# A change to a kernel

A Trainium2 kernel in raw Bass. Each change is traced through the code before it is run; then its result is given, and at the end why.

## The inputs

The reference program's inputs, by name, type and shape:

~~~text
x: float32 [32, 128, 512]
ctx_2048: float32 [32, 128, 512]
L0_attn_Wq: float32 [512, 512]
L0_attn_Wk: float32 [512, 512]
L0_attn_Wv: float32 [512, 512]
L0_attn_Wo: float32 [512, 512]
L0_xattn_gamma: float32 []
L0_ffn_w1: float32 [2048, 512]
L0_ffn_b1: float32 [2048]
L0_ffn_ln_g: float32 [2048]
L0_ffn_ln_b: float32 [2048]
L0_ffn_w2: float32 [512, 2048]
L0_ffn_b2: float32 [512]
~~~

## The kernel

This version passes the check below. Parts that the changes do not touch are left out, as marked.

~~~python
from contextlib import ExitStack
import concourse.bass as bass
import numpy as np
from concourse import mybir
F32 = mybir.dt.float32
F32R = mybir.dt.float32r
BF16 = mybir.dt.bfloat16
ALU = mybir.AluOpType
ACT = mybir.ActivationFunctionType
AX = mybir.AxisListType
P = 128
S = 128
D = 512
KC = D // P
NH = 16
DH = D // NH
HPC = P // DH
XH = 8
XD = S // XH
F = 2048
FC = F // P
EPS = 1e-5
# ... lines 23 to 28 left out
ROUND = 12582912.0
def rows(ap, b, n=P):
    return ap[bass.ds(b * n, n), :]
def later(b):
    return not (isinstance(b, int) and b == 0)
def pipeline(eng, NB, depth, step, also=None):
    for t in range(depth + 1):
        step(t, lambda k: k <= t)
        if also:
            also(t)
    with eng.Fori(depth + 1, NB) as t:
        step(t, lambda k: True)
    for t in range(NB, NB + depth):
        step(t, lambda k: t - k < NB)
def self_attention(nc, NB, t_in, scratch):
    with ExitStack() as ctx:
        def sb(name, shape, dt=F32):
            return ctx.enter_context(nc.sbuf_tensor("a_" + name, shape, dt))
        def sem(name):
            return ctx.enter_context(nc.semaphore("a_" + name))
# ... lines 49 to 53 left out
        ident = sb("ident", [P, P])
        ident_b = sb("ident_b", [P, P], BF16)
# ... lines 56 to 74 left out
        rden = sb("rden", [P, NH])
# ... lines 76 to 82 left out
        neg_half = sb("neg_half", [P, 1])
        rstd = sb("rstd", [P, 1])
        x1 = sb("x1", [P, D])
# ... lines 86 to 90 left out
        bank = [ctx.enter_context(nc.psum_tensor(f"a_bank{i}", [P, D], F32)) for i in range(8)]
# ... lines 92 to 96 left out
        pool_const = sem("pool_const")
# ... lines 98 to 132 left out
        pool_passed = sem("pool_passed")
        dve_passed = sem("dve_passed")
        CONSTS = 4 + HPC
# ... lines 136 to 254 left out
        def _(act):
# ... lines 256 to 287 left out
            def exponentials(b, g):
                act.wait_ge(sub_done, 4 * b + 2 * g + 2)
                act.activation(prob[:, 8 * g:8 * g + 8, :], prob[:, 8 * g:8 * g + 8, :], ACT.Exp,
                               scale=float(1.0 / np.sqrt(np.float32(DH)))).then_inc(exp_done, 1)
# ... lines 292 to 320 left out
        def _(dve):
# ... lines 322 to 358 left out
            def residual(b):
                dve.wait_ge(out_done, b + 1)
                dve.wait_ge(x_ld, 16 * b + 16)
                if later(b):
                    dve.wait_ge(x1_done, b)
                dve.tensor_tensor(x1_sum[:, :], v_ps[:, :], x[:, :], ALU.add).then_inc(sum_done, 1)
# ... lines 365 to 385 left out
            def normalise(b, g):
                av = (o_ps, bank[0])[g]
                a3 = av[:, 0:8 * (DH + 1)].rearrange("p (h d) -> p h d", h=8)
                dve.wait_ge(av_done, 2 * b + 1 + g)
                dve.reciprocal(rden[:, 8 * g:8 * g + 8], a3[:, :, DH]).then_inc(rden_done, 1)
                dve.wait_ge(rden_done, 2 * b + 2 + g)
                if later(b):
                    dve.wait_ge(oT_done, b)
                dve.tensor_tensor(o[:, 8 * g:8 * g + 8, :], a3[:, :, 0:DH],
                                  rden[:, 8 * g:8 * g + 8].unsqueeze(2).broadcast_to([P, 8, DH]),
                                  ALU.mult).then_inc(o_done, 1)
# ... lines 397 to 449 left out
            def transpose(b, src, dst, ready, at):
                pe.wait_ge(ready, at)
                for c in range(KC):
                    last = pe.transpose(dst[:, c * P:(c + 1) * P], src[:, c * P:(c + 1) * P], ident[:, :])
                last.then_inc(tr_done, 1)
# ... lines 455 to 535 left out
def cross_attention(nc, NB, t_in, scratch, ffn_stage, ffn_abs):
# ... lines 537 to 547 left out
    with ExitStack() as ctx:
        def sb(name, shape, dt=F32):
            return ctx.enter_context(nc.sbuf_tensor("b_" + name, shape, dt))
        def sem(name):
            return ctx.enter_context(nc.semaphore("b_" + name))
        xs = [[sb(f"xs{p}{g}", [ROWS, XG, D], BF16) for g in range(2)] for p in range(2)]
        cs = [[sb(f"cs{p}{g}", [ROWS, XG, D], BF16) for g in range(2)] for p in range(2)]
        ident = sb("ident", [P, P])
# ... lines 556 to 566 left out
        rden = sb("rden", [P, XH * D // P])
# ... lines 568 to 589 left out
        pool_passed = sem("pool_passed")
# ... lines 591 to 730 left out
        def _(act):
            def copy_heads(b, g, first=False):
# ... lines 733 to 735 left out
                act.activation(heads[g][:, :], av_ps[g][:, :], ACT.Copy).then_inc(heads_done, 1)
            def negate_max(b, g, first=False):
# ... lines 738 to 740 left out
                act.activation(neg_max[g][:, :], m_ps[MT][0:XG * KC, 0:P], ACT.Copy, scale=-1.0).then_inc(
                    neg_done, 1)
            def step(t, first, second=False, last=False):
                for n in range(XH):
                    for j in range(XG):
# ... lines 746 to 749 left out
                        act.activation(prob[u % 8][:, :], e_ps[E_BANK[u]][:, :], ACT.Exp, scale=0.25).then_inc(
# ... lines 751 to 766 left out
        def _(dve):
# ... lines 768 to 773 left out
            def reciprocals(b, first=False):
# ... lines 775 to 779 left out
                dve.tensor_scalar(rden[:, :], rcp[:, :], gamma[:, 0:1], None, ALU.mult).then_inc(rden_done, 1)
# ... lines 781 to 785 left out
            def step(s, p, first, second, last):
                t = 2 * s + p
                for n in range(XH):
# ... lines 789 to 793 left out
                    if last and n in (0, XH - 1):
                        m = min(n, 1)
                        dve.wait_ge(ffn_ld[m], 16 * KC)
                        for c in range(KC):
                            dve.tensor_reduce(ffn_abs[:, m, c:c + 1], ffn_stage[m][:, c * F:(c + 1) * F], AX.X,
                                              ALU.add, apply_absolute_value=True).then_inc(ffn_sums, 1)
# ... lines 800 to 806 left out
        def _(pe):
# ... lines 808 to 820 left out
            def transpose_max(s, p, g, beside=None):
# ... lines 822 to 824 left out
                pe.transpose(m_ps[MT][0:XG * KC, 0:P], smax[g][:, :], ident[:, :]).then_inc(mt_done, 1)
# ... lines 826 to 837 left out
            def step(s, p, first, second, last):
                t = 2 * s + p
                for n in range(XH):
# ... lines 841 to 859 left out
                    elif not first:
# ... lines 861 to 868 left out
                    transpose_max(0, 0, 0, beside=18)
            pe.wait_ge(ones_done, 6)
            pairs(pe, pair)
# ... lines 872 to 877 stand in the diff
        def sem(name):
            return ctx.enter_context(nc.semaphore("c_" + name))
        w1 = sb("w1", [P, KC, F], BF16)
        w2 = sb("w2", [P, FC, D], BF16)
        w_sum = sb("w_sum", [P, 2])
# ... lines 883 to 890 stand in the diff
        neg_half = sb("neg_half", [P, 1])
        magic = sb("magic", [P, 1])
# ... lines 893 to 926 stand in the diff
        dn_rms = sb("dn_rms", [P, 1])
        dn_top = sb("dn_top", [P, 1])
# ... lines 929 to 951 stand in the diff
        w_scaled = sem("w_scaled")
        w_clipped = sem("w_clipped")
        w_done = sem("w_done")
        up_ld = sem("up_ld")
        heads_scaled = sem("heads_scaled")
        x2_sum_done = sem("x2_sum_done")
        up_stat = sem("up_stat")
# ... lines 959 to 1011 stand in the diff
                        sp.wait_ge(x2_sum_done, t)
                    src = scratch["heads"][bass.ds(t * (2 * P), 2 * P), :].rearrange(
                        "(h r) q -> h r q", r=2 * XD)[:, 0:XD, :]
                    sp.dma_start(head[:, :], src).then_inc(up_ld, 16)
# ... lines 1016 to 1021 stand in the diff
                if on(5):
# ... lines 1023 to 1156 stand in the diff
                    if g == 0 and later(b):
# ... lines 1158 to 1187 stand in the diff
                dve.tensor_reduce(w_sum[:, m:m + 1], w_abs[:, m, :], AX.X, ALU.add).then_inc(w_red, 1)
                dve.wait_ge(w_tot, m + 1)
                dve.tensor_scalar(w_mean[:, m:m + 1], y_ps[:, m:m + 1], 1.0 / (D * F), EPS, ALU.mult,
                                  ALU.max).then_inc(w_red, 1)
                dve.wait_ge(w_red, 3 * m + 2)
                dve.reciprocal(w_scale[:, m:m + 1], w_mean[:, m:m + 1]).then_inc(w_red, 1)
            def clip(m, c):
                part = stage[m][:, c * F:(c + 1) * F]
                dve.wait_ge(w_scaled, KC * m + c + 1)
                dve.tensor_scalar(part, part, ROUND - 1.0, ROUND + 1.0, ALU.max, ALU.min).then_inc(w_clipped, 1)
            def scales(top, inv, q, dq, big, rms, m, s, b):
                dve.tensor_scalar(top, big, rms, 1e-5, ALU.mult, ALU.max).then_inc(s, 1)
                dve.wait_ge(s, 4 * b + 1)
                dve.reciprocal(inv, top).then_inc(s, 1)
# ... lines 1202 to 1288 stand in the diff
                dve.wait_ge(xq_done, 2 * b + 1)
# ... lines 1290 to 1359 stand in the diff
                if t < 2:
                    for c in range(KC):
                        clip(t, c)
            pipeline(dve, NB, 6, step, also=matrices)
        @block.tensor
        def _(pe):
            pe.wait_ge(const_ld, 16 * CONSTS)
            for m in range(2):
                pe.wait_ge(w_red, 3 * m + 1)
                pe.matmul(y_ps[:, m:m + 1], ones[:, :], w_sum[:, m:m + 1], start=True, stop=True).then_inc(w_tot, 1)
            def transpose_h(b, g):
                pe.wait_ge(hq_done, b + 1)
                if later(b):
                    pe.wait_ge(hqT_done, 2 * b - 1 + g)
                for c in range(8):
                    at = (8 * g + c) * P
                    last = pe.transpose(hqT_ps[g][:, c * P:(c + 1) * P], hq[:, at:at + P], ident_b[:, :])
                last.then_inc(hqT_tr, 1)
# ... lines 1378 to 1420 stand in the diff
    x1 = dram("scratch_x1", [NB * P, D])
    x2 = dram("scratch_x2", [NB * P, D])
# ... lines 1423 to 1425 left out
    rden = dram("scratch_rden", [NB * XH, D])
    per_part = rden.rearrange("r (c q) -> (r c) q", q=XH * D // P)
    self_attention(nc, NB, t_in, {"x1": x1, "x_part": x_part, "c_part": c_part})
    with ExitStack() as ctx:
        stage = [ctx.enter_context(nc.sbuf_tensor(f"stage{m}", [P, KC * F], F32)) for m in range(2)]
        w_abs = ctx.enter_context(nc.sbuf_tensor("w_abs", [P, 2, KC], F32))
        cross_attention(nc, NB, t_in, {"x_part": x_part, "c_part": c_part, "heads": heads, "rden": per_part},
                        stage, w_abs)
        feed_forward(nc, NB, t_in, {"heads": heads, "rden": rden, "x1": x1, "x2": x2}, stage, w_abs, out)
def tables():
# ... lines 1436 to 1440 left out
    return {
        "cos": np.repeat(cos, 2, axis=1).astype(np.float32),
        "sin": np.stack([-sin, sin], axis=-1).reshape(S, DH).astype(np.float32),
        "ident": np.eye(P, dtype=np.float32),
        "ident_b": bf16(np.eye(P)),
# ... lines 1446 to 1448 left out
def kernel(**inputs):
# ... lines 1450 to 1452 left out
    x, ctx = a["x"], a["ctx_2048"]
    NB = x.shape[0]
# ... lines 1455 to 1469 left out
    t_in = {k[3:]: nc.dram_tensor(k, v.shape, mybir.dt.from_np(v.dtype), kind="ExternalInput").ap()
            for k, v in arrays.items()}
    for k in ("ident_b", "mask"):
        t_in[k] = t_in[k].bitcast(BF16)
# ... lines 1474 to 1477 left out
~~~

## The check

Each version is built for the chip and then run in the instruction-level simulator with its race detector on. The run must end, and the outputs must be finite and agree with the reference within bounds. A version can fail by a data race, a semaphore race, a deadlock, NaN or inf, wrong values, a read of memory that it has not written, or a refusal by the build. The simulator fills memory that was never written with NaN and refuses most reads of bytes that still belong to an earlier tile.

## Change 1, to the kernel above

~~~diff
--- before.py
+++ after.py
@@ -872,6 +872,8 @@
             products(NB // 2 - 1, 1, XH - 1)
 def feed_forward(nc, NB, t_in, scratch, stage, w_abs, out):
     N1 = F // D
+    B1_ROWS = 3
+    LAG = 4
     with ExitStack() as ctx:
         def sb(name, shape, dt=F32):
             return ctx.enter_context(nc.sbuf_tensor("c_" + name, shape, dt))
@@ -883,8 +885,11 @@
         w_mean = sb("w_mean", [P, 2])
         w_scale = sb("w_scale", [P, 2])
         ones = sb("ones", [P, P])
+        ident = sb("ident", [P, P])
         ident_b = sb("ident_b", [P, P], BF16)
-        b1 = sb("b1", [P, F])
+        b1_in = sb("b1_in", [1, F])
+        b1_lo = sb("b1_lo", [1, F], F32R)
+        b1_rows = sb("b1_rows", [B1_ROWS, F], F32R)
         ln_g = sb("ln_g", [P, F])
         ln_b = sb("ln_b", [P, F])
         b2 = sb("b2", [P, D])
@@ -893,34 +898,36 @@
         head = sb("head", [P, D])
         rden = sb("rden", [P, D])
         x1 = sb("x1", [P, D])
+        x2_head = sb("x2_head", [P, D])
         x2_sum = sb("x2_sum", [P, D])
         x2 = sb("x2", [P, D])
-        square = sb("square", [P, D])
         up_bn = sb("up_bn", [P, 6])
         up_mv = sb("up_mv", [P, 2])
         up_var = sb("up_var", [P, 1])
         up_rstd = sb("up_rstd", [P, 1])
-        up_ss = sb("up_ss", [P, 1])
         up_max = sb("up_max", [P, 1])
+        up_ratio = sb("up_ratio", [P, 1])
         up_ms = sb("up_ms", [P, 1])
         up_rms = sb("up_rms", [P, 1])
         up_top = sb("up_top", [P, 1])
         up_inv = sb("up_inv", [P, 1])
         up_q = sb("up_q", [P, 1])
-        up_dq = sb("up_dq", [P, 1])
+        up_dq = sb("up_dq", [P, LAG])
+        up_dq_move = sb("up_dq_move", [P, LAG])
+        up_undq = sb("up_undq", [P, 1])
+        up_undq_part = sb("up_undq_part", [P, B1_ROWS], F32R)
+        undqT = sb("undqT", [B1_ROWS, P], F32R)
         xq_f = sb("xq_f", [P, D])
         xq = sb("xq", [P, D], BF16)
         xqT = sb("xqT", [P, KC, P], BF16)
-        h_up = sb("h_up", [P, F])
         h_act = sb("h_act", [P, F])
-        mid_bn = sb("mid_bn", [P, N1, 6])
-        mid_mv = sb("mid_mv", [P, 2])
+        square = sb("square", [P, F])
+        mid_sum = sb("mid_sum", [P, 1])
+        mid_neg = sb("mid_neg", [P, 1])
+        mid_ss = sb("mid_ss", [P, 1])
         mid_var = sb("mid_var", [P, 1])
         mid_rstd = sb("mid_rstd", [P, 1])
-        mid_bias = sb("mid_bias", [P, 1])
-        h_norm = sb("h_norm", [P, F])
         h_ln = sb("h_ln", [P, F])
-        h_square = sb("h_square", [P, F])
         dn_ss = sb("dn_ss", [P, 1])
         dn_max = sb("dn_max", [P, 1])
         dn_ms = sb("dn_ms", [P, 1])
@@ -929,23 +936,27 @@
         dn_inv = sb("dn_inv", [P, 1])
         dn_q = sb("dn_q", [P, 1])
         dn_dq = sb("dn_dq", [P, 1])
-        hq_f = sb("hq_f", [P, F])
         hq = sb("hq", [P, F], BF16)
         hqT = sb("hqT", [P, FC, P], BF16)
         x2_again = sb("x2_again", [P, D])
-        y = sb("y", [P, D])
+        x2_b2 = sb("x2_b2", [P, D])
         y_sum = sb("y_sum", [P, D])
         dn_bn = sb("dn_bn", [P, 6])
         dn_mv = sb("dn_mv", [P, 2])
         dn_var = sb("dn_var", [P, 1])
         dn_rstd = sb("dn_rstd", [P, 1])
         result = sb("result", [P, D])
-        h_ps = [ctx.enter_context(nc.psum_tensor(f"c_h{i}", [P, D], F32)) for i in range(N1)]
-        xqT_ps = ctx.enter_context(nc.psum_tensor("c_xqT_ps", [P, 2 * D], BF16))
+        h_ps = ctx.enter_context(nc.psum_tensor("c_h", [P, N1, D], F32))
+        xqT_ps = ctx.enter_context(nc.psum_tensor("c_xqT_ps", [P, D], F32))
         hqT_ps = [ctx.enter_context(nc.psum_tensor(f"c_hqT_ps{i}", [P, 2 * D], BF16)) for i in range(2)]
         y_ps = ctx.enter_context(nc.psum_tensor("c_y_ps", [P, D], F32))
+        xqT_half = xqT_ps[:, 0:D // 2].bitcast(BF16)
+        undqT_ps = xqT_ps[0:B1_ROWS, D // 2:D // 2 + P]
         const_ld = sem("const_ld")
         vector_ld = sem("vector_ld")
+        b1_ld = sem("b1_ld")
+        b1_split = sem("b1_split")
+        b1_rows_ld = sem("b1_rows_ld")
         pool_const = sem("pool_const")
         w_red = sem("w_red")
         w_tot = sem("w_tot")
@@ -959,53 +970,57 @@
         up_rstd_done = sem("up_rstd_done")
         x2_done = sem("x2_done")
         x2_st = sem("x2_st")
-        up_ss_done = sem("up_ss_done")
         up_max_done = sem("up_max_done")
-        up_ms_done = sem("up_ms_done")
         up_rms_done = sem("up_rms_done")
         up_scales = sem("up_scales")
+        undq_done = sem("undq_done")
+        dq_taken = sem("dq_taken")
+        dq_moved = sem("dq_moved")
         xq_done = sem("xq_done")
         xqT_tr = sem("xqT_tr")
+        undqT_tr = sem("undqT_tr")
         xqT_done = sem("xqT_done")
         h_done = sem("h_done")
-        h_up_done = sem("h_up_done")
         silu_done = sem("silu_done")
         gelu_done = sem("gelu_done")
-        mid_stat = sem("mid_stat")
+        mid_neg_done = sem("mid_neg_done")
+        mid_ss_done = sem("mid_ss_done")
         mid_rstd_done = sem("mid_rstd_done")
-        mid_bias_done = sem("mid_bias_done")
-        norm_done = sem("norm_done")
         gain_done = sem("gain_done")
         h_ln_done = sem("h_ln_done")
         dn_ss_done = sem("dn_ss_done")
         dn_max_done = sem("dn_max_done")
-        dn_ms_done = sem("dn_ms_done")
         dn_rms_done = sem("dn_rms_done")
         dn_scales = sem("dn_scales")
-        hq_f_done = sem("hq_f_done")
+        rounded = sem("rounded")
         hq_done = sem("hq_done")
         hqT_tr = sem("hqT_tr")
         hqT_done = sem("hqT_done")
         y_ps_done = sem("y_ps_done")
-        y_done = sem("y_done")
         x2_again_ld = sem("x2_again_ld")
+        x2_b2_done = sem("x2_b2_done")
         y_sum_done = sem("y_sum_done")
         dn_stat = sem("dn_stat")
         dn_rstd_done = sem("dn_rstd_done")
         result_done = sem("result_done")
         out_st = sem("out_st")
         dve_passed = sem("dve_passed")
-        CONSTS = 2
-        VECTORS = 4
+        pool_passed = sem("pool_passed")
+        CONSTS = 3
+        VECTORS = 3
         block = ctx.enter_context(nc.Block())
         @block.sync
         def _(sp):
-            for c, d in ((ones[:, :], t_in["ones"]), (ident_b[:, :], t_in["ident_b"])):
+            for c, d in ((ones[:, :], t_in["ones"]), (ident_b[:, :], t_in["ident_b"]), (ident[:, :], t_in["ident"])):
                 sp.dma_start(c, d).then_inc(const_ld, 16)
+            sp.dma_start(b1_in[:, :], t_in["b1"].unsqueeze(0)).then_inc(b1_ld, 16)
             def vectors(t):
                 if t == 0:
-                    for c, v in ((b1, "b1"), (ln_g, "ln_g"), (ln_b, "ln_b"), (b2, "b2")):
+                    for c, v in ((ln_g, "ln_g"), (ln_b, "ln_b"), (b2, "b2")):
                         sp.dma_start(c[:, :], t_in[v].partition_broadcast(P)).then_inc(vector_ld, 16)
+                    sp.wait_ge(b1_split, 2)
+                    sp.dma_start(b1_rows[1:2, :].bitcast(F32), b1_lo[:, :].bitcast(F32)).then_inc(b1_rows_ld, 16)
+                    sp.dma_start(b1_rows[2:3, :].bitcast(F32), b1_rows[0:1, :].bitcast(F32)).then_inc(b1_rows_ld, 16)
             def step(t, on):
                 if on(0):
                     if later(t):
@@ -1016,6 +1031,9 @@
                     src = scratch["rden"][bass.ds(t * XH, XH), :].unsqueeze(1).broadcast_to([XH, XD, D])
                     sp.dma_start(rden[:, :], src).then_inc(up_ld, 16)
                     sp.dma_start(x1[:, :], rows(scratch["x1"], t)).then_inc(up_ld, 16)
+                if on(7):
+                    sp.wait_ge(result_done, t - 6)
+                    sp.dma_start(rows(out, t - 7), result[:, :]).then_inc(out_st, 16)
                 if on(1):
                     sp.wait_ge(x2_done, t)
                     sp.dma_start(rows(scratch["x2"], t - 1), x2[:, :]).then_inc(x2_st, 16)
@@ -1023,134 +1041,179 @@
                     b = t - 5
                     sp.wait_ge(x2_st, 16 * b + 16)
                     if later(b):
-                        sp.wait_ge(y_sum_done, b)
+                        sp.wait_ge(x2_b2_done, b)
                     sp.dma_start(x2_again[:, :], rows(scratch["x2"], b)).then_inc(x2_again_ld, 16)
-                if on(6):
-                    sp.wait_ge(result_done, t - 5)
-                    sp.dma_start(rows(out, t - 6), result[:, :]).then_inc(out_st, 16)
-            pipeline(sp, NB, 6, step, also=vectors)
+            pipeline(sp, NB, 7, step, also=vectors)
             sp.wait_ge(out_st, 16 * NB)
             sp.wait_ge(x2_st, 16 * NB)
         @block.gpsimd
         def _(pool):
             pool.memset(neg_half[:, :], -0.5).then_inc(pool_const, 1)
             pool.memset(magic[:, :], ROUND).then_inc(pool_const, 1)
+            pool.memset(up_dq[:, :], 1.0).then_inc(pool_const, 1)
+            pool.wait_ge(b1_ld, 16)
+            pool.tensor_scalar(b1_rows[0:1, :], b1_in[:, :], 1.0, 0.0, ALU.mult, ALU.add).then_inc(b1_split, 1)
+            pool.wait_ge(b1_split, 1)
+            pool.tensor_tensor(b1_lo[:, :], b1_in[:, :], b1_rows[0:1, :].bitcast(F32), ALU.subtract).then_inc(b1_split, 1)
             def unshift(m, c):
                 dst = (w1 if m == 0 else w2)[:, :, :].rearrange("p a b -> p (a b)")
                 pool.wait_ge(w_clipped, KC * m + c + 1)
                 pool.tensor_scalar(dst[:, c * F:(c + 1) * F], stage[m][:, c * F:(c + 1) * F], 1.0, -ROUND,
                                    ALU.mult, ALU.add).then_inc(w_done, 1)
             def x2_power(b):
-                pool.wait_ge(up_stat, 3 * b + 3)
+                pool.wait_ge(up_stat, 2 * b + 2)
                 if later(b):
                     pool.wait_ge(x2_done, b)
+                pool.sem_inc(pool_passed, 1)
+                pool.tensor_scalar(up_var[:, :], up_mv[:, 1:2], 1.0, EPS, ALU.mult, ALU.add).then_inc(up_rstd_done, 1)
+                pool.wait_ge(up_rstd_done, 2 * b + 1)
                 pool.tensor_tensor(up_rstd[:, :], up_var[:, :], neg_half[:, :], ALU.pow).then_inc(up_rstd_done, 1)
-            def offset(b):
-                pool.wait_ge(gain_done, b + 1)
-                if later(b):
-                    pool.wait_ge(dn_max_done, b)
-                    pool.wait_ge(dn_ss_done, b)
-                    pool.wait_ge(hq_f_done, b)
-                pool.tensor_tensor(h_ln[:, :], h_norm[:, :], ln_b[:, :], ALU.add).then_inc(h_ln_done, 1)
-            def mid_power(b):
-                pool.wait_ge(mid_stat, 6 * b + 6)
-                if later(b):
-                    pool.wait_ge(norm_done, b)
-                pool.tensor_tensor(mid_rstd[:, :], mid_var[:, :], neg_half[:, :], ALU.pow).then_inc(mid_rstd_done, 1)
-            def final_power(b):
-                pool.wait_ge(dn_stat, 3 * b + 3)
-                if later(b):
-                    pool.wait_ge(result_done, b)
-                pool.tensor_tensor(dn_rstd[:, :], dn_var[:, :], neg_half[:, :], ALU.pow).then_inc(dn_rstd_done, 1)
-            def residual(b):
-                pool.wait_ge(y_done, b + 1)
-                pool.wait_ge(x2_again_ld, 16 * b + 16)
-                if later(b):
-                    pool.wait_ge(result_done, b)
-                pool.tensor_tensor(y_sum[:, :], y[:, :], x2_again[:, :], ALU.add).then_inc(y_sum_done, 1)
-            def down_power(b):
-                pool.wait_ge(dn_ms_done, b + 1)
-                if later(b):
-                    pool.wait_ge(dn_scales, 4 * b)
-                pool.tensor_tensor(dn_rms[:, :], dn_ms[:, :], neg_half[:, :], ALU.pow).then_inc(dn_rms_done, 1)
             def up_power(b):
-                pool.wait_ge(up_ms_done, b + 1)
+                pool.wait_ge(up_rstd_done, 2 * b + 2)
+                pool.sem_inc(pool_passed, 1)
+                pool.tensor_scalar(up_ratio[:, :], up_mv[:, 1:2], up_rstd[:, 0:1], up_rstd[:, 0:1], ALU.mult,
+                                   ALU.mult).then_inc(up_rms_done, 1)
+                pool.wait_ge(up_rms_done, 3 * b + 1)
+                pool.sem_inc(pool_passed, 1)
+                pool.tensor_scalar(up_ms[:, :], up_ratio[:, :], 1.0, EPS, ALU.mult, ALU.add).then_inc(up_rms_done, 1)
+                pool.wait_ge(up_rms_done, 3 * b + 2)
                 if later(b):
                     pool.wait_ge(up_scales, 4 * b)
                 pool.tensor_tensor(up_rms[:, :], up_ms[:, :], neg_half[:, :], ALU.pow).then_inc(up_rms_done, 1)
-            def gain(b):
-                pool.wait_ge(norm_done, b + 1)
-                if not later(b):
+            def scale_heads(b):
+                pool.wait_ge(up_ld, 48 * b + 48)
+                if later(b):
+                    pool.wait_ge(x2_sum_done, b)
+                pool.tensor_tensor(x2_head[:, :], head[:, :], rden[:, :], ALU.mult).then_inc(heads_scaled, 1)
+            def mid_power(b):
+                pool.wait_ge(mid_ss_done, b + 1)
+                if later(b):
+                    pool.wait_ge(h_ln_done, b)
+                pool.sem_inc(pool_passed, 1)
+                pool.tensor_scalar(mid_var[:, :], mid_ss[:, :], 1.0 / F, EPS, ALU.mult, ALU.add).then_inc(
+                    mid_rstd_done, 1)
+                pool.wait_ge(mid_rstd_done, 2 * b + 1)
+                pool.tensor_tensor(mid_rstd[:, :], mid_var[:, :], neg_half[:, :], ALU.pow).then_inc(mid_rstd_done, 1)
+            def undo_scale(b):
+                pool.wait_ge(up_scales, 4 * b + 4)
+                pool.sem_inc(pool_passed, 1)
+                pool.tensor_scalar(up_undq[:, :], up_inv[:, :], w_scale[:, 0:1], 127.0, ALU.mult, ALU.mult).then_inc(
+                    undq_done, 1)
+                pool.wait_ge(undq_done, 3 * b + 1)
+                if later(b):
+                    pool.wait_ge(undqT_tr, b)
+                pool.sem_inc(pool_passed, 1)
+                pool.tensor_scalar(up_undq_part[:, 0:2], up_undq[:, 0:1].broadcast_to([P, 2]), 1.0, 0.0, ALU.mult,
+                                   ALU.add).then_inc(undq_done, 1)
+                pool.wait_ge(undq_done, 3 * b + 2)
+                pool.tensor_tensor(up_undq_part[:, 2:3], up_undq[:, :], up_undq_part[:, 0:1].bitcast(F32),
+                                   ALU.subtract).then_inc(undq_done, 1)
+            def move_scale(b):
+                pool.wait_ge(up_scales, 4 * b + 4)
+                if later(b):
+                    pool.wait_ge(dq_moved, b)
+                pool.sem_inc(pool_passed, 1)
+                pool.tensor_scalar(up_dq_move[:, 0:LAG - 1], up_dq[:, 0:LAG - 1], 1.0, 0.0, ALU.mult, ALU.add).then_inc(
+                    dq_taken, 1)
+                pool.wait_ge(dq_taken, b + 1)
+                if isinstance(b, int):
+                    if b >= LAG - 1:
+                        pool.wait_ge(silu_done, b - LAG + 2)
+                else:
+                    pool.wait_ge(silu_done, b - LAG + 2)
+                pool.sem_inc(pool_passed, 1)
+                pool.tensor_scalar(up_dq[:, 1:LAG], up_dq_move[:, 0:LAG - 1], 1.0, 0.0, ALU.mult, ALU.add).then_inc(
+                    dq_moved, 1)
+            def down_power(b):
+                pool.wait_ge(dn_ss_done, b + 1)
+                if later(b):
+                    pool.wait_ge(dn_scales, 4 * b)
+                pool.sem_inc(pool_passed, 1)
+                pool.tensor_scalar(dn_ms[:, :], dn_ss[:, :], 1.0 / F, EPS, ALU.mult, ALU.add).then_inc(dn_rms_done, 1)
+                pool.wait_ge(dn_rms_done, 2 * b + 1)
+                pool.tensor_tensor(dn_rms[:, :], dn_ms[:, :], neg_half[:, :], ALU.pow).then_inc(dn_rms_done, 1)
+            def add_b2(b):
+                pool.wait_ge(x2_again_ld, 16 * b + 16)
+                if later(b):
+                    pool.wait_ge(y_sum_done, b)
+                else:
                     pool.wait_ge(vector_ld, 16 * VECTORS)
-                pool.tensor_tensor(h_norm[:, :], h_norm[:, :], ln_g[:, :], ALU.mult).then_inc(gain_done, 1)
+                pool.tensor_tensor(x2_b2[:, :], x2_again[:, :], b2[:, :], ALU.add).then_inc(x2_b2_done, 1)
+            def final_power(b):
+                pool.wait_ge(dn_stat, 2 * b + 2)
+                if later(b):
+                    pool.wait_ge(result_done, b)
+                pool.sem_inc(pool_passed, 1)
+                pool.tensor_scalar(dn_var[:, :], dn_mv[:, 1:2], 1.0, EPS, ALU.mult, ALU.add).then_inc(dn_rstd_done, 1)
+                pool.wait_ge(dn_rstd_done, 2 * b + 1)
+                pool.tensor_tensor(dn_rstd[:, :], dn_var[:, :], neg_half[:, :], ALU.pow).then_inc(dn_rstd_done, 1)
+            def negative_mean(b):
+                pool.wait_ge(gelu_done, b + 1)
+                if later(b):
+                    pool.wait_ge(mid_ss_done, b)
+                    pool.wait_ge(gain_done, b)
+                pool.sem_inc(pool_passed, 1)
+                pool.tensor_scalar(mid_neg[:, :], mid_sum[:, :], -1.0 / F, 0.0, ALU.mult, ALU.add).then_inc(
+                    mid_neg_done, 1)
             def step(t, on):
                 if on(1):
+                    x2_power(t - 1)
                     up_power(t - 1)
-                if on(3):
-                    mid_power(t - 3)
+                if on(0):
+                    scale_heads(t)
+                if on(5):
+                    mid_power(t - 5)
+                if on(1):
+                    undo_scale(t - 1)
+                    move_scale(t - 1)
+                elif isinstance(t, int) and NB < t < NB + LAG - 1:
+                    drain_scale(t - 1)
+                if on(5):
+                    down_power(t - 5)
+                    add_b2(t - 5)
+                if on(6):
+                    final_power(t - 6)
                 if on(4):
-                    down_power(t - 4)
-                if on(0):
-                    x2_power(t)
-                if on(5):
-                    residual(t - 5)
-                if on(3):
-                    gain(t - 3)
-                    offset(t - 3)
-                if on(5):
-                    final_power(t - 5)
-            pool.wait_ge(pool_const, 2)
+                    negative_mean(t - 4)
+            def drain_scale(b):
+                pool.wait_ge(dq_moved, b)
+                pool.sem_inc(pool_passed, 1)
+                pool.tensor_scalar(up_dq_move[:, 0:LAG - 1], up_dq[:, 0:LAG - 1], 1.0, 0.0, ALU.mult,
+                                   ALU.add).then_inc(dq_taken, 1)
+                pool.wait_ge(dq_taken, b + 1)
+                pool.wait_ge(silu_done, b - LAG + 2)
+                pool.sem_inc(pool_passed, 1)
+                pool.tensor_scalar(up_dq[:, 1:LAG], up_dq_move[:, 0:LAG - 1], 1.0, 0.0, ALU.mult,
+                                   ALU.add).then_inc(dq_moved, 1)
+            pool.wait_ge(pool_const, 3)
             def matrices(t):
                 if t < 2:
                     for c in range(KC):
                         unshift(t, c)
-            pipeline(pool, NB, 5, step, also=matrices)
+            pipeline(pool, NB, 6, step, also=matrices)
         @block.scalar
         def _(act):
-            act.wait_ge(pool_const, 2)
+            act.wait_ge(pool_const, 3)
             def scale(m, c):
                 if c == 0:
                     act.wait_ge(w_red, 3 * m + 3)
                 part = stage[m][:, c * F:(c + 1) * F]
                 act.activation(part, part, ACT.Identity, bias=magic[:, 0:1],
                                scale=w_scale[:, m:m + 1]).then_inc(w_scaled, 1)
-            def x2_square(b):
-                act.wait_ge(x2_done, b + 1)
-                if later(b):
-                    act.wait_ge(up_ms_done, b)
-                act.activation(square[:, :], x2[:, :], ACT.Square, accum_out=up_ss[:, 0:1]).then_inc(up_ss_done, 1)
-            def h_ln_square(b):
-                act.wait_ge(h_ln_done, b + 1)
-                if later(b):
-                    act.wait_ge(dn_ms_done, b)
-                act.activation(h_square[:, :], h_ln[:, :], ACT.Square, accum_out=dn_ss[:, 0:1]).then_inc(
-                    dn_ss_done, 1)
-            def normalise(b):
-                act.wait_ge(mid_bias_done, b + 1)
-                if later(b):
-                    act.wait_ge(h_ln_done, b)
-                act.activation(h_norm[:, :], h_act[:, :], ACT.Identity, bias=mid_bias[:, 0:1],
-                               scale=mid_rstd[:, 0:1]).then_inc(norm_done, 1)
-            def silu(b):
-                act.wait_ge(h_up_done, N1 * b + N1)
-                if later(b):
-                    act.wait_ge(norm_done, b)
-                act.activation(h_act[:, :], h_up[:, :], ACT.Silu).then_inc(silu_done, 1)
-            def round_h(b):
-                act.wait_ge(dn_scales, 4 * b + 4)
-                if later(b):
-                    act.wait_ge(hq_done, b)
-                act.activation(hq_f[:, :], h_ln[:, :], ACT.Identity, bias=magic[:, 0:1],
-                               scale=dn_q[:, 0:1]).then_inc(hq_f_done, 1)
-            def gelu(b):
-                act.wait_ge(silu_done, b + 1)
-                act.activation(h_act[:, :], h_act[:, :], ACT.Gelu).then_inc(gelu_done, 1)
+            def h_square(b):
+                act.wait_ge(mid_neg_done, b + 1)
+                if later(b):
+                    act.wait_ge(mid_rstd_done, 2 * b - 1)
+                act.activation(square[:, :], h_act[:, :], ACT.Square, bias=mid_neg[:, 0:1],
+                               accum_out=mid_ss[:, 0:1]).then_inc(mid_ss_done, 1)
             def xq_transposed(b):
                 act.wait_ge(xqT_tr, b + 1)
                 if later(b):
-                    act.wait_ge(h_done, N1 * b)
-                act.activation(xqT[:, :, :], xqT_ps[:, 0:D].rearrange("p (c n) -> p c n", c=KC),
-                               ACT.Copy).then_inc(xqT_done, 1)
+                    act.wait_ge(h_done, b)
+                act.activation(xqT[:, :, :], xqT_half.rearrange("p (c n) -> p c n", c=KC), ACT.Copy).then_inc(
+                    xqT_done, 1)
+                act.wait_ge(undqT_tr, b + 1)
+                act.activation(undqT[:, :], undqT_ps, ACT.Copy).then_inc(xqT_done, 1)
             def hq_transposed(b):
                 for g in range(2):
                     act.wait_ge(hqT_tr, 2 * b + 1 + g)
@@ -1158,30 +1221,49 @@
                         act.wait_ge(y_ps_done, b)
                     act.activation(hqT[:, 8 * g:8 * g + 8, :], hqT_ps[g][:, :].rearrange("p (c n) -> p c n", c=8),
                                    ACT.Copy).then_inc(hqT_done, 1)
+            def silu(b):
+                act.wait_ge(h_done, b + 1)
+                act.wait_ge(dq_moved, b + LAG - 1)
+                if later(b):
+                    act.wait_ge(gain_done, b)
+                act.activation(h_act[:, :], h_ps[:, :, :].rearrange("p n d -> p (n d)"), ACT.Silu,
+                               scale=up_dq[:, LAG - 1:LAG]).then_inc(silu_done, 1)
+            def h_ln_square(b):
+                act.wait_ge(h_ln_done, b + 1)
+                if later(b):
+                    act.wait_ge(dn_rms_done, 2 * b - 1)
+                act.activation(square[:, :], h_ln[:, :], ACT.Square, accum_out=dn_ss[:, 0:1]).then_inc(dn_ss_done, 1)
+            def gelu(b):
+                act.wait_ge(silu_done, b + 1)
+                if later(b):
+                    act.wait_ge(mid_neg_done, b)
+                act.activation(h_act[:, :], h_act[:, :], ACT.Gelu, accum_out=mid_sum[:, 0:1]).then_inc(gelu_done, 1)
+            def round_h(b):
+                act.wait_ge(dn_scales, 4 * b + 4)
+                act.activation(h_ln[:, :], h_ln[:, :], ACT.Identity, bias=magic[:, 0:1],
+                               scale=dn_q[:, 0:1]).then_inc(rounded, 1)
             def step(t, on):
+                if on(5):
+                    h_square(t - 5)
+                if on(3):
+                    xq_transposed(t - 3)
+                if on(6):
+                    hq_transposed(t - 6)
                 if on(4):
-                    h_ln_square(t - 4)
-                if on(3):
-                    normalise(t - 3)
-                if on(1):
-                    xq_transposed(t - 1)
-                if on(2):
-                    silu(t - 2)
+                    silu(t - 4)
+                if on(5):
+                    h_ln_square(t - 5)
                 if on(4):
-                    round_h(t - 4)
-                if on(2):
-                    gelu(t - 2)
-                if on(0):
-                    x2_square(t)
-                if on(4):
-                    hq_transposed(t - 4)
+                    gelu(t - 4)
+                if on(5):
+                    round_h(t - 5)
             for c in range(KC):
                 scale(0, c)
             def second_matrix(t):
                 if t == 0:
                     for c in range(KC):
                         scale(1, c)
-            pipeline(act, NB, 4, step, also=second_matrix)
+            pipeline(act, NB, 6, step, also=second_matrix)
         @block.vector
         def _(dve):
             def mean(m):
@@ -1202,87 +1284,59 @@
                 dve.tensor_scalar(dq, top, w_mean[:, m:m + 1], 1.0 / 127.0, ALU.mult, ALU.mult).then_inc(s, 1)
                 dve.wait_ge(s, 4 * b + 2)
                 dve.tensor_scalar(q, inv, rms, 127.0, ALU.mult, ALU.mult).then_inc(s, 1)
-            def scale_heads(b):
-                dve.wait_ge(up_ld, 48 * b + 48)
-                if later(b):
-                    dve.wait_ge(x2_done, b)
-                dve.tensor_tensor(x2_sum[:, :], head[:, :], rden[:, :], ALU.mult).then_inc(heads_scaled, 1)
+            def x2_stats(b):
+                dve.wait_ge(x2_sum_done, b + 1)
+                if later(b):
+                    dve.wait_ge(up_rms_done, 3 * b)
+                dve.bn_stats(up_bn[:, :], x2_sum[:, :]).then_inc(up_stat, 1)
+                dve.wait_ge(up_stat, 2 * b + 1)
+                dve.sem_inc(dve_passed, 1)
+                dve.bn_aggr(up_mv[:, :], up_bn[:, :]).then_inc(up_stat, 1)
+            def quantise_h(b):
+                dve.wait_ge(rounded, b + 1)
+                if later(b):
+                    dve.wait_ge(hqT_tr, 2 * b)
+                dve.tensor_scalar(hq[:, :], h_ln[:, :], ROUND, 127.0, ALU.subtract, ALU.min).then_inc(hq_done, 1)
+            def gain(b):
+                dve.wait_ge(mid_neg_done, b + 1)
+                if later(b):
+                    dve.wait_ge(hq_done, b)
+                else:
+                    dve.wait_ge(vector_ld, 16 * VECTORS)
+                dve.scalar_tensor_tensor(h_ln[:, :], h_act[:, :], mid_neg[:, 0:1], ln_g[:, :], ALU.add,
+                                         ALU.mult).then_inc(gain_done, 1)
+            def x2_norm(b):
+                dve.wait_ge(up_rstd_done, 2 * b + 2)
+                if later(b):
+                    dve.wait_ge(x2_st, 16 * b)
+                dve.tensor_scalar(x2[:, :], x2_sum[:, :], up_mv[:, 0:1], up_rstd[:, 0:1], ALU.subtract,
+                                  ALU.mult).then_inc(x2_done, 1)
             def x2_max(b):
                 dve.wait_ge(x2_done, b + 1)
                 dve.tensor_reduce(up_max[:, :], x2[:, :], AX.X, ALU.max, apply_absolute_value=True).then_inc(
                     up_max_done, 1)
-            def add_x1(b):
-                dve.wait_ge(heads_scaled, b + 1)
-                dve.tensor_tensor(x2_sum[:, :], x2_sum[:, :], x1[:, :], ALU.add).then_inc(x2_sum_done, 1)
-            def h_stats(b):
-                dve.wait_ge(gelu_done, b + 1)
-                for n in range(N1):
-                    dve.bn_stats(mid_bn[:, n, :], h_act[:, n * D:(n + 1) * D]).then_inc(mid_stat, 1)
-            def product_up(b, n):
-                dve.wait_ge(h_done, N1 * b + n + 1)
-                if n == 0 and later(b):
-                    dve.wait_ge(silu_done, b)
-                if n == 0 and not later(b):
-                    dve.wait_ge(vector_ld, 16 * VECTORS)
-                dve.scalar_tensor_tensor(h_up[:, n * D:(n + 1) * D], h_ps[n][:, :], up_dq[:, 0:1],
-                                         b1[:, n * D:(n + 1) * D], ALU.mult, ALU.add).then_inc(h_up_done, 1)
-            def h_aggregate(b):
-                dve.wait_ge(mid_stat, 6 * b + 4)
-                dve.sem_inc(dve_passed, 1)
-                dve.bn_aggr(mid_mv[:, :], mid_bn[:, :, :].rearrange("p n k -> p (n k)")).then_inc(mid_stat, 1)
-                dve.wait_ge(mid_stat, 6 * b + 5)
-                dve.tensor_scalar(mid_var[:, :], mid_mv[:, 1:2], EPS, None, ALU.add).then_inc(mid_stat, 1)
-            def x2_mean_square(b):
-                dve.wait_ge(up_ss_done, b + 1)
-                dve.tensor_scalar(up_ms[:, :], up_ss[:, :], 1.0 / D, EPS, ALU.mult, ALU.add).then_inc(up_ms_done, 1)
-            def h_bias(b):
-                dve.wait_ge(mid_rstd_done, b + 1)
-                if later(b):
-                    dve.wait_ge(norm_done, b)
-                dve.scalar_tensor_tensor(mid_bias[:, :], mid_mv[:, 0:1], -1.0, mid_rstd[:, :], ALU.mult,
-                                         ALU.mult).then_inc(mid_bias_done, 1)
-            def h_mean_square(b):
-                dve.wait_ge(dn_ss_done, b + 1)
-                dve.tensor_scalar(dn_ms[:, :], dn_ss[:, :], 1.0 / F, EPS, ALU.mult, ALU.add).then_inc(dn_ms_done, 1)
-            def x2_stats(b):
-                dve.wait_ge(x2_sum_done, b + 1)
-                dve.bn_stats(up_bn[:, :], x2_sum[:, :]).then_inc(up_stat, 1)
+            def offset(b):
+                dve.wait_ge(mid_rstd_done, 2 * b + 2)
+                dve.wait_ge(gain_done, b + 1)
+                dve.scalar_tensor_tensor(h_ln[:, :], h_ln[:, :], mid_rstd[:, 0:1], ln_b[:, :], ALU.mult,
+                                         ALU.add).then_inc(h_ln_done, 1)
+            def x2_scales(b):
+                dve.wait_ge(up_max_done, b + 1)
+                dve.wait_ge(up_rms_done, 3 * b + 3)
+                if later(b):
+                    dve.wait_ge(undq_done, 3 * b)
+                    dve.wait_ge(dq_taken, b)
+                scales(up_top[:, :], up_inv[:, :], up_q[:, :], up_dq[:, 0:1], up_max[:, :], up_rms[:, 0:1], 0,
+                       up_scales, b)
             def h_max(b):
                 dve.wait_ge(h_ln_done, b + 1)
                 dve.tensor_reduce(dn_max[:, :], h_ln[:, :], AX.X, ALU.max, apply_absolute_value=True).then_inc(
                     dn_max_done, 1)
-            def product_down(b):
+            def down(b):
                 dve.wait_ge(y_ps_done, b + 1)
-                if later(b):
-                    dve.wait_ge(y_sum_done, b)
-                dve.scalar_tensor_tensor(y[:, :], y_ps[:, :], dn_dq[:, 0:1], b2[:, :], ALU.mult,
-                                         ALU.add).then_inc(y_done, 1)
-            def x2_aggregate(b):
-                dve.wait_ge(up_stat, 3 * b + 1)
-                dve.sem_inc(dve_passed, 1)
-                dve.bn_aggr(up_mv[:, :], up_bn[:, :]).then_inc(up_stat, 1)
-                dve.wait_ge(up_stat, 3 * b + 2)
-                dve.tensor_scalar(up_var[:, :], up_mv[:, 1:2], EPS, None, ALU.add).then_inc(up_stat, 1)
-            def h_scales(b):
-                dve.wait_ge(dn_max_done, b + 1)
-                dve.wait_ge(dn_rms_done, b + 1)
-                if later(b):
-                    dve.wait_ge(hq_f_done, b)
-                scales(dn_top[:, :], dn_inv[:, :], dn_q[:, :], dn_dq[:, :], dn_max[:, :], dn_rms[:, 0:1], 1,
-                       dn_scales, b)
-            def x2_scales(b):
-                dve.wait_ge(up_max_done, b + 1)
-                dve.wait_ge(up_rms_done, b + 1)
-                scales(up_top[:, :], up_inv[:, :], up_q[:, :], up_dq[:, :], up_max[:, :], up_rms[:, 0:1], 0,
-                       up_scales, b)
-            def y_stats(b):
-                dve.wait_ge(y_sum_done, b + 1)
-                dve.bn_stats(dn_bn[:, :], y_sum[:, :]).then_inc(dn_stat, 1)
-                dve.wait_ge(dn_stat, 3 * b + 1)
-                dve.sem_inc(dve_passed, 1)
-                dve.bn_aggr(dn_mv[:, :], dn_bn[:, :]).then_inc(dn_stat, 1)
-                dve.wait_ge(dn_stat, 3 * b + 2)
-                dve.tensor_scalar(dn_var[:, :], dn_mv[:, 1:2], EPS, None, ALU.add).then_inc(dn_stat, 1)
+                dve.wait_ge(x2_b2_done, b + 1)
+                dve.scalar_tensor_tensor(y_sum[:, :], y_ps[:, :], dn_dq[:, 0:1], x2_b2[:, :], ALU.mult,
+                                         ALU.add).then_inc(y_sum_done, 1)
             def quantise_x2(b):
                 dve.wait_ge(up_scales, 4 * b + 4)
                 dve.tensor_scalar(xq_f[:, :], x2[:, :], up_q[:, 0:1], ROUND, ALU.mult, ALU.add).then_inc(xq_done, 1)
@@ -1290,70 +1344,58 @@
                 if later(b):
                     dve.wait_ge(xqT_tr, b)
                 dve.tensor_scalar(xq[:, :], xq_f[:, :], ROUND, 127.0, ALU.subtract, ALU.min).then_inc(xq_done, 1)
-            def x2_norm(b):
-                dve.wait_ge(up_rstd_done, b + 1)
-                if later(b):
-                    dve.wait_ge(x2_st, 16 * b)
-                    dve.wait_ge(up_ss_done, b)
-                dve.tensor_scalar(x2[:, :], x2_sum[:, :], up_mv[:, 0:1], up_rstd[:, 0:1], ALU.subtract,
-                                  ALU.mult).then_inc(x2_done, 1)
+            def y_stats(b):
+                dve.wait_ge(y_sum_done, b + 1)
+                dve.bn_stats(dn_bn[:, :], y_sum[:, :]).then_inc(dn_stat, 1)
+                dve.wait_ge(dn_stat, 2 * b + 1)
+                if later(b):
+                    dve.wait_ge(dn_rstd_done, 2 * b - 1)
+                dve.sem_inc(dve_passed, 1)
+                dve.bn_aggr(dn_mv[:, :], dn_bn[:, :]).then_inc(dn_stat, 1)
+            def h_scales(b):
+                dve.wait_ge(dn_max_done, b + 1)
+                dve.wait_ge(dn_rms_done, 2 * b + 2)
+                if later(b):
+                    dve.wait_ge(rounded, b)
+                scales(dn_top[:, :], dn_inv[:, :], dn_q[:, :], dn_dq[:, :], dn_max[:, :], dn_rms[:, 0:1], 1,
+                       dn_scales, b)
+            def add_x1(b):
+                dve.wait_ge(heads_scaled, b + 1)
+                dve.tensor_tensor(x2_sum[:, :], x2_head[:, :], x1[:, :], ALU.add).then_inc(x2_sum_done, 1)
             def final_norm(b):
-                dve.wait_ge(dn_rstd_done, b + 1)
+                dve.wait_ge(dn_rstd_done, 2 * b + 2)
                 if later(b):
                     dve.wait_ge(out_st, 16 * b)
                 dve.tensor_scalar(result[:, :], y_sum[:, :], dn_mv[:, 0:1], dn_rstd[:, 0:1], ALU.subtract,
                                   ALU.mult).then_inc(result_done, 1)
-            def quantise_h(b):
-                dve.wait_ge(hq_f_done, b + 1)
-                if later(b):
-                    dve.wait_ge(hqT_tr, 2 * b)
-                dve.tensor_scalar(hq[:, :], hq_f[:, :], ROUND, 127.0, ALU.subtract, ALU.min).then_inc(hq_done, 1)
             def step(t, on):
+                if on(1):
+                    x2_stats(t - 1)
+                if on(6):
+                    quantise_h(t - 6)
+                if on(5):
+                    gain(t - 5)
+                if on(1):
+                    x2_norm(t - 1)
+                    x2_max(t - 1)
+                if on(5):
+                    offset(t - 5)
+                if on(1):
+                    x2_scales(t - 1)
                 if on(5):
                     h_max(t - 5)
-                if on(1):
-                    x2_norm(t - 1)
+                if on(6):
+                    down(t - 6)
+                if on(1):
+                    quantise_x2(t - 1)
+                if on(6):
+                    y_stats(t - 6)
                 if on(5):
                     h_scales(t - 5)
-                if on(6):
-                    y_stats(t - 6)
-                if on(1):
-                    x2_max(t - 1)
-                if on(2):
-                    product_up(t - 2, 0)
-                if on(0):
-                    scale_heads(t)
-                if on(5):
-                    quantise_h(t - 5)
                 if on(0):
                     add_x1(t)
-                if on(2):
-                    product_up(t - 2, 1)
-                    product_up(t - 2, 2)
-                if on(3):
-                    h_stats(t - 3)
-                if on(1):
-                    x2_mean_square(t - 1)
-                if on(3):
-                    h_aggregate(t - 3)
-                if on(0):
-                    x2_stats(t)
-                if on(2):
-                    product_up(t - 2, 3)
-                if on(3):
-                    h_bias(t - 3)
-                if on(1):
-                    x2_scales(t - 1)
                 if on(6):
                     final_norm(t - 6)
-                if on(1):
-                    quantise_x2(t - 1)
-                if on(4):
-                    h_mean_square(t - 4)
-                if on(0):
-                    x2_aggregate(t)
-                if on(5):
-                    product_down(t - 5)
             mean(0)
             mean(1)
             def matrices(t):
@@ -1378,43 +1420,46 @@
             def transpose_x2(b):
                 pe.wait_ge(xq_done, 2 * b + 2)
                 if later(b):
-                    pe.wait_ge(xqT_done, b)
+                    pe.wait_ge(xqT_done, 2 * b)
                 for c in range(KC):
-                    last = pe.transpose(xqT_ps[:, c * P:(c + 1) * P], xq[:, c * P:(c + 1) * P], ident_b[:, :])
+                    last = pe.transpose(xqT_half[:, c * P:(c + 1) * P], xq[:, c * P:(c + 1) * P], ident_b[:, :])
                 last.then_inc(xqT_tr, 1)
-            def multiply_up(b, n):
-                if n == 0:
-                    pe.wait_ge(xqT_done, b + 1)
+                pe.wait_ge(undq_done, 3 * b + 3)
+                pe.transpose(undqT_ps, up_undq_part[:, :].bitcast(F32), ident[:, :]).then_inc(undqT_tr, 1)
+            def multiply_up(b):
+                pe.wait_ge(xqT_done, 2 * b + 2)
                 if not later(b):
                     pe.wait_ge(w_done, KC)
+                    pe.wait_ge(b1_rows_ld, 32)
                 else:
-                    pe.wait_ge(h_up_done, N1 * b - N1 + n + 1)
-                for c in range(KC):
-                    last = pe.matmul(h_ps[n][:, :], xqT[:, c, :], w1[:, c, n * D:(n + 1) * D],
-                                     start=(c == 0), stop=(c == KC - 1))
+                    pe.wait_ge(silu_done, b)
+                for n in range(N1):
+                    pe.matmul(h_ps[:, n, :], undqT[:, :], b1_rows[:, n * D:(n + 1) * D], start=True, stop=False)
+                for n in range(N1):
+                    for c in range(KC):
+                        last = pe.matmul(h_ps[:, n, :], xqT[:, c, :], w1[:, c, n * D:(n + 1) * D],
+                                         start=False, stop=(c == KC - 1))
                 last.then_inc(h_done, 1)
             def multiply_down(b):
                 pe.wait_ge(hqT_done, 2 * b + 2)
                 if later(b):
-                    pe.wait_ge(y_done, b)
+                    pe.wait_ge(y_sum_done, b)
                 else:
                     pe.wait_ge(w_done, 2 * KC)
                 for c in range(FC):
                     last = pe.matmul(y_ps[:, :], hqT[:, c, :], w2[:, c, :], start=(c == 0), stop=(c == FC - 1))
                 last.then_inc(y_ps_done, 1)
             def step(t, on):
-                if on(0):
-                    transpose_x2(t)
-                    for n in range(N1 - 1):
-                        multiply_up(t, n)
+                if on(6):
+                    transpose_h(t - 6, 0)
+                    transpose_h(t - 6, 1)
+                if on(2):
+                    transpose_x2(t - 2)
+                if on(6):
+                    multiply_down(t - 6)
                 if on(3):
-                    transpose_h(t - 3, 0)
-                    transpose_h(t - 3, 1)
-                if on(0):
-                    multiply_up(t, N1 - 1)
-                if on(3):
-                    multiply_down(t - 3)
-            pipeline(pe, NB, 3, step)
+                    multiply_up(t - 3)
+            pipeline(pe, NB, 6, step)
 def decoder_layer(nc, NB, t_in, out):
     def dram(name, shape, dt=F32):
         return nc.dram_tensor(name, shape, dt, kind="Internal").ap()
~~~

### Trace

1. The hunks in diff order.
 - Constants `B1_ROWS = 3`, `LAG = 4`.
 - SBUF: `b1` becomes `b1_in`, `b1_lo`, `b1_rows`. `ident`, `x2_head`, `x2_b2`, the four-column `up_dq` with `up_dq_move`, and `up_undq`, `up_undq_part`, `undqT` arrive. `h_up`, `h_norm`, `h_square`, `hq_f`, `y` go.
 - PSUM: `h_ps` is one tensor of N1 banks. `xqT_ps` is one F32 bank holding `xqT_half` and `undqT_ps`.
 - Semaphores renamed and recounted; `CONSTS = 3`, `VECTORS = 3`.
 - SP: b1 loads, depth 7, output store at stage 7.
 - Pool: statistics, `scale_heads`, `undo_scale`, `move_scale`, `drain_scale`, `add_b2`, `negative_mean`.
 - ACT: Silu from PSUM with a scale, Gelu with an accumulator, two squares, in-place rounding, a second copy in `xq_transposed`.
 - DVE: new `gain`, `offset`, `down`, new order.
 - PE: a transpose of the inverse scale, a b1 matmul ahead of the products, new stages.

2. Space. Removed are b1, h_up, h_norm, h_square and hq_f at 8 KiB each, plus y and the old square at 2 KiB. Added are three 8 KiB b1 buffers, square at 8 KiB, two 2 KiB buffers and small ones. SBUF shrinks. PSUM is 4 + 1 + 2 + 1 = 8 banks. Both fit.

3. The b1 start-up. Pool waits `b1_ld` 16, writes `b1_rows[0:1]`, waits `b1_split` 1, then writes `b1_lo`. SP waits `b1_split` 2, then fills rows 1 and 2. PE waits `b1_rows_ld` 32, the full count of two DMAs. Every row has a writer before the first matmul. SP issues the `b1_in` load before that wait, so there is no start-up cycle.

4. Arithmetic of the bias. `scales` gives dq = top·w_mean/127, and `up_undq` is inv·w_scale·127 = 1/dq. The transposed rows are hi, hi, lo and the b1 rows are hi, lo, hi. The sum is b1/dq less the lo·lo term, and Silu scales by dq. The values are right.

5. The shift register. dq(b) enters column 0, and moves b, b+1, b+2 take it to column 3. `silu` waits `dq_moved` at b + 3, which matches. Move m overwrites column 3 after `silu_done` m − 2, so silu(m−3) has read it; m = 3 waits 1. The next dq write waits `dq_taken` b. At the tail, t = NB+1 and NB+2 run `drain_scale(NB)` and `(NB+1)`, giving NB + 2 moves in all, exactly what silu(NB−1) needs. Columns 1 to 3 hold the memset 1.0 before data. This closes.

6. Can a middle trip t deadlock?
 - DVE begins with `x2_stats(t-1)` and `quantise_h(t-6)`, fed by trip t−1. `gain(t-5)` needs `negative_mean` from Pool trip t−1.
 - `offset(t-5)` needs `mid_power` from Pool trip t, which needs `h_square` from ACT trip t, which needs trip t−1.
 - Pool `move_scale(t-1)` needs silu(t−4) on ACT trip t. That silu follows `hq_transposed(t-6)`, which needs PE `transpose_h` and DVE `quantise_h`, both early in the trip. It also needs t−1 moves, made by Pool trip t−1.
 - PE `transpose_x2(t-2)` needs ACT `xq_transposed(t-3)`, whose transposes ran in PE trip t−1.
 - `down(t-6)` needs `add_b2(t-6)` from Pool trip t−1; `add_b2(t-5)` then needs `down(t-6)`.
 - No edge points backwards. Trips 0 and 1 interleave the weight work without a cycle.

7. Buffer reuse.
 - `h_ln`: gain(b) waits `hq_done` b, after round_h(b−1) and both statistic reads.
 - `up_mv`: `x2_stats` waits `up_rms_done` 3b, and x2_norm(b−1) precedes `add_x1(b)` on DVE, whose `x2_sum_done` `x2_stats(b)` waits for.
 - `mid_neg`: waits `mid_ss_done` and `gain_done`. `mid_rstd`: waits `h_ln_done`.
 - `up_inv`: `x2_scales` waits `undq_done` 3b. `up_undq_part`: waits `undqT_tr` b.
 - `undqT` and `xqT`: wait `h_done` b.
 - `h_act`: silu(b) waits `gain_done` b; h_square(b−1) is earlier on ACT, whose queue the Trainium skill (ScalarE/VectorE queues in PSUM) calls strict FIFO. That states queue order rather than completion, so this read-before-write carries a small residue.
 - `y_sum` is similar on DVE: final_norm(b−1) then down(b).

8. Matmul flags. For each n, `start=True` on the b1 matmul, then four products with `start=False` in the same bank. Groups in different n lie in different banks, so no group clears another. Silu reads only after the single `h_done`, and the next group waits `silu_done` b.

9. The shared bank. `xqT_half = xqT_ps[:, 0:D // 2].bitcast(BF16)` takes bytes 0 to 1023 of a partition and `undqT_ps = xqT_ps[0:B1_ROWS, D // 2:D // 2 + P]` bytes 1024 to 1535 of partitions 0 to 2. Bytes are disjoint; bank and quadrant 0 are the same. Are the two engines kept apart there?
 - PE: `last.then_inc(xqT_tr, 1)`, then `pe.wait_ge(undq_done, 3 * b + 3)`, then the transpose into `undqT_ps`.
 - ACT: `act.wait_ge(xqT_tr, b + 1)`, then the copy that reads `xqT_half` on all partitions; only after that copy `act.wait_ge(undqT_tr, b + 1)`.
 - For b = 0: `xqT_tr` = 1 releases ACT's read. PE's next wait is `undq_done` 3, an increment by Pool that does not depend on ACT's copy. Pool's `undo_scale(0)` waits only on `up_scales` and on its own `undq_done`. So the PE write and the ACT read of one bank are both released, with nothing between.
 - In steady state `undq_done` for t−2 is already set from Pool trip t−1, so PE goes straight from its last xq transpose to the undq transpose.
 - The other direction is guarded: the next xq transposes wait `xqT_done` 2b, after both copies.
 - The Trainium skill's PSUM page says a TensorE write and a ScalarE read on one bank × quadrant collide even at disjoint columns, and asks for a guard by bank. For b = 0 this pair has no guard.

10. Operands. Pool touches no PSUM. The fp32 transpose takes [128, 3] to [3, 128] with `ident`, loaded under `CONSTS = 3`. `undqT` is rounded to F32R on the ACT write; rows 1 and 2 of `b1_rows` copy already rounded values. The Trainium skill does not say how a build judges F32R producers.

11. Weighing. Counts, values, reuse and progress close. The unguarded access is PE's `undqT_ps` transpose against ACT's `xqT_half` copy in one bank, present in block 0. Forecast: a PSUM bank conflict reported as a race. The doubt is whether the detector judges the pair by bank and ordering, or only by actual overlap in time, where PE's short transpose may finish before ACT's read begins.

Verdict before the run: it fails with a data race (chance of passing: 35 in 100).

### Result

The version failed with a data race.

~~~text
PsumBankConflict: PSUM bank conflict (core 0): Activation READ(c_xqT_ps) and the earlier PE WRITE(c_xqT_ps) both use PSUM bank 4, partitions 0-31, and nothing orders them: the earlier instruction is PE instruction #6343 and engine Activation is only synchronized with PE instructions through #6342.
Prior Instruction I-6362 :  PE Matmult wait:S[c_undq_done]>=3 out=[dt.float32@c_xqT_ps_set+256:[[512, 3], [1, 128]]] in=[dt.float32@c_ident_set:[[128, 128], [1, 128]], dt.float32@c_up_undq_part_set:[[3, 128], [1, 3]]] start_tensor_calc=True stop_tensor_calc=True is_transpose=True tile_size=(128, 32) tile_position=(0, 0)  update:S[c_undqT_tr]++1
Current Instruction I-5567 : ACT Activation wait:S[c_xqT_tr]>=1 out=[dt.bfloat16@c_xqT_set:[[512, 128], [1, 512]]] in=[dt.bfloat16@c_xqT_ps_set:[[1024, 128], [1, 512]], 0, 1, 0] func=ActivationFunctionType.Copy  update:S[c_xqT_done]++1
~~~

## Trying a fix

Step 9 found this fault: PE #6343, released by `undq_done` at 3, writes `undqT_ps` in bank 4, while ACT's copy of `xqT_half`, released by `xqT_tr` at 1, is synchronized only through #6342. ACT must wait on `undqT_tr` before its first read of the bank.

~~~diff
--- before.py
+++ after.py
@@ -1209,9 +1209,9 @@
             def xq_transposed(b):
                 act.wait_ge(xqT_tr, b + 1)
+                act.wait_ge(undqT_tr, b + 1)
                 if later(b):
                     act.wait_ge(h_done, b)
                 act.activation(xqT[:, :, :], xqT_half.rearrange("p (c n) -> p c n", c=KC), ACT.Copy).then_inc(
                     xqT_done, 1)
-                act.wait_ge(undqT_tr, b + 1)
                 act.activation(undqT[:, :], undqT_ps, ACT.Copy).then_inc(xqT_done, 1)
             def hq_transposed(b):
~~~

Both PE writes of a block now precede both ACT reads, and the next block's first transpose still waits `xqT_done` at 2b. `undqT_tr` needs `undq_done` from an earlier Pool trip and never ACT's copy, so no cycle arises; counts and space stay. The remaining risk is a hidden second fault, such as the F32R operands or the read of `h_act` by `h_square` before `silu` rewrites it on ACT. Chance of passing: 77 in 100.

The patched version failed with a data race.

~~~text
RaceCondition: Single-core race (core 0)
WRITE(c_h_act) without proper synchronization with prior op READ(c_h_act) which is Activation instruction #1555, but this WRITE is only synchronized with Activation instructions through #1554.
Prior Instruction I-5581 : ACT Activation wait:S[c_mid_neg_done]>=1 out=[dt.float32@c_square_set:[[2048, 128], [1, 2048]], dt.float32@c_mid_ss_set:[[1, 128], [1, 1]]] in=[dt.float32@c_h_act_set:[[2048, 128], [1, 2048]], dt.float32@c_mid_neg_set:[[1, 128], [1, 1]], 1, 0] func=ActivationFunctionType.Square  update:S[c_mid_ss_done]++1
Current Instruction I-5590 : ACT Activation wait:S[c_gain_done]>=1 out=[dt.float32@c_h_act_set:[[2048, 128], [1, 2048]]] in=[dt.float32@c_h_set:[[2048, 128], [1, 2048]], 0, dt.float32@c_up_dq_set+3:[[4, 128], [1, 1]], 0] func=ActivationFunctionType.Silu  update:S[c_silu_done]++1
~~~

### A second try, on top of the first

The first try's cause was right and the bank conflict is gone; the race that step 7 left as a small residue now shows. The prior READ is `h_square(0)`, ACT instruction #1555, behind `mid_neg_done` at 1; the current WRITE is `silu(1)` behind `gain_done` at 1. In ACT trip 5 `h_square(t - 5)` is issued before `silu(t - 4)`, but `gain_done` covers DVE's read in `gain(0)` and the ACT instructions it followed, through #1554 only. Queue order alone is not completion. The changed `silu`, waiting only for `gain_done`, sets it off. It must also wait for `mid_ss_done` at b, which `h_square(b - 1)` raises. In the printed code the other same-engine reuses, such as `y_sum` under `y_ps_done`, are covered by waits that lead back to the earlier access itself or to a later instruction.

~~~diff
--- before.py
+++ after.py
@@ -1227,4 +1227,5 @@
                 if later(b):
                     act.wait_ge(gain_done, b)
+                    act.wait_ge(mid_ss_done, b)
                 act.activation(h_act[:, :], h_ps[:, :, :].rearrange("p n d -> p (n d)"), ACT.Silu,
                                scale=up_dq[:, LAG - 1:LAG]).then_inc(silu_done, 1)
~~~

`mid_ss_done` rises once a block, so a wait at b covers `h_square(b - 1)`, the last ACT read of `h_act` before `silu(b)` overwrites it. That square stands earlier in the same ACT trip and needs nothing from this `silu`, so no cycle arises. No count or space changes. What remains is a later fault in the tail, such as `drain_scale`, or wrong values; traced counts speak against both. Chance of passing: 82 in 100.

The patched version passed the check.

The first try's run no longer reports the bank conflict, and the second try's run shows that the wait on `mid_ss_done` closes the `h_act` race; the patched version was not run on a chip. Both edits cure. The first leaves the wait on `xqT_tr` redundant. Making PE's `undqT_ps` transpose wait for the copy where it now stands would instead deadlock from block 1: the copy waits for `h_done` at b, which `multiply_up(b - 1)` raises later in the same PE trip. The second try's words that `silu` waits only for `gain_done` are too short: it also waits for `h_done` and `dq_moved`, but neither leads back to `h_square(b - 1)`.

## Why change 1 failed

The first rule comes from the message and from the page that step 9 names: two engines must be ordered per bank and quadrant, even at disjoint columns. The old `xqT_ps` held only the xq transposes, and the next ones waited on `xqT_done`, so the same ACT wait was enough there.

The run of the first try gives the other rule: with no drain between, a compute instruction's read is finished for a later compute write of its own engine only when a wait leads back to that read or to a later compute instruction of that engine. Before the change `silu` waited on `norm_done`, raised by ACT's own `normalise`, which read `h_act`.

A chip would be exposed to the bank conflict too: overlap there raises `PSUM_COLLISION` and mostly corrupts the read. Whether the two overlap in time was not run.

The trace in hindsight. The forecast was right, and step 9 decided it. The recounts hold: 4 + 1 + 2 + 1 = 8 banks, NB + 2 moves in all, and silu(NB−1) waiting for NB + 2.

The result settles the doubt of step 11: the detector complains because "nothing orders them", with bank and partitions as its measure. Step 10's open F32R question is settled by the pass of the patched version, which leaves those operands as they were.

The residue in step 7 is no small one for `h_act`: once the bank conflict was mended, the check reported it as a race. Step 11's word that reuse closes is therefore false. The likeness that step 7 draws to `y_sum` does not hold: the wait on `y_ps_done` leads back through `hqT_done`, `hqT_tr` and `hq_done` to `quantise_h(b)`, which follows final_norm(b−1) on DVE, and the patched version passes with those lines unchanged.

To carry over. When a change puts a second output into a PSUM bank that another engine accesses, check that each TensorE write to that bank and quadrant is ordered before or after each of that engine's accesses there, not only the write to the columns it reads. When a reader moves to another engine, check also that each earlier read of the buffer on the writer's own engine is still covered by a wait.
